# A change to a kernel

A Trainium2 kernel in Tile for eight cores. Each change is traced through the code before it is run; then its result is given, and at the end why.

## The inputs

From the reference program:

~~~python
kernel_name = 'mk_sandwich_d2_jaxref_r4_734202'
~~~

The reference program's inputs, by name, type and shape, before any split over the cores:

~~~text
L0_attn_x: bfloat16 [4, 1024, 256]
L0_attn_Wq: bfloat16 [256, 256]
L0_attn_Wk: bfloat16 [256, 256]
L0_attn_Wv: bfloat16 [256, 256]
L0_ffn_theta: bfloat16 [256, 256]
L0_ffn_phi: bfloat16 [256, 256]
L0_ffn_theta_noise: bfloat16 [256, 256]
L0_ffn_phi_noise: bfloat16 [256, 256]
L1_attn_w_qkv: bfloat16 [3, 16, 16, 256]
L1_attn_w_o: bfloat16 [256, 256]
L1_ffn_w1_w: bfloat16 [1024, 256]
L1_ffn_w1_s: bfloat16 [1024]
L1_ffn_w2_w: bfloat16 [1024, 256]
L1_ffn_w2_s: bfloat16 [1024]
L1_ffn_h1_w: bfloat16 [1024, 1024]
L1_ffn_h1_s: bfloat16 [1024]
L1_ffn_h2_w: bfloat16 [1024, 1024]
L1_ffn_h2_s: bfloat16 [1024]
L1_ffn_w3_w: bfloat16 [256, 1024]
L1_ffn_w3_s: bfloat16 [256]
~~~

## The kernel

This version passes the check below.

~~~python
import math
from contextlib import ExitStack
import ml_dtypes
import numpy as np
import concourse.bass as bass
import concourse.tile as tile
from concourse import mybir
BF = mybir.dt.bfloat16
F32 = mybir.dt.float32
ACT = mybir.ActivationFunctionType
ALU = mybir.AluOpType
AX = mybir.AxisListType
GROUPS = [list(range(8))]
LAG = 3
EPS = 1e-5
ALL8 = ("core_a", "core_b", "hbm")
def input_shard_spec():
    return {
        "L0_attn_x": (("core_a", "core_b"), None, None),
        "L1_ffn_w1_w": (ALL8, None),
        "L1_ffn_w2_w": (ALL8, None),
        "L1_ffn_h1_w": (ALL8, None),
        "L1_ffn_h2_w": (ALL8, None),
        "L1_ffn_w3_w": (None, ALL8),
        "L1_ffn_w1_s": (ALL8,),
        "L1_ffn_w2_s": (ALL8,),
        "L1_ffn_h1_s": (ALL8,),
        "L1_ffn_h2_s": (ALL8,),
    }
def const_table():
    t = np.zeros((2, 128, 192), np.float32)
    i = np.arange(128)
    q = np.arange(64)
    for j in range(2):
        ok = (i[None, :] <= i[:, None]) if j == 1 else (i[None, :] < i[:, None])
        t[j, :, 0:128] = np.where(ok, 0.0, -1e30)
        t[j, 0:64, 128:192] = q[:, None] <= q[None, :]
        t[j, 64:128, 128:192] = (q[:, None] <= q[None, :]) if j == 1 else (q[:, None] < q[None, :])
    return t.astype(ml_dtypes.bfloat16)
def static_table():
    t = np.zeros((128, 264), np.float32)
    i = np.arange(128)
    t[:, 0:128] = np.eye(128)
    t[:, 128:256] = np.where(i[None, :] <= i[:, None], 0.0, -1e30)
    t[:, 256:264] = i[:, None] // 16 == np.arange(8)[None, :]
    return t.astype(ml_dtypes.bfloat16)
def kernel(tc, ins, outs):
    nc = tc.nc
    out = outs[0]
    V, S, P, G, D = nc.vector, nc.scalar, nc.tensor, nc.gpsimd, nc.sync
    with (
        tc.sbuf_pool(name="cst", bufs=1) as cst,
        tc.sbuf_pool(name="wk", bufs=2) as wk,
        tc.psum_pool(name="ps", bufs=1) as ps,
    ):
        def psA(shape, dt=F32, name="pa"):
            return ps.tile(shape, dt, name=name, tag="pa", bufs=3)
        def psS(shape, dt=F32, name="pS"):
            return ps.tile(shape, dt, name=name, tag="pS", bufs=2)
        def copy(eng, out, in_):
            (eng.copy if eng is S else eng.tensor_copy)(out=out, in_=in_)
        jd = D.partition_id() % 2
        pid_v = V.partition_id()
        jv = pid_v % 2
        jp = P.partition_id() % 2
        jg = G.partition_id() % 2
        ctab = nc.inline_tensor(const_table(), name="ctab")
        stab = nc.inline_tensor(static_table(), name="stab")
        xb = cst.tile([128, 4, 2, 256], BF, name="xb", tag="g0")
        x_src = ins["L0_attn_x"][0].rearrange("(w p two) d -> p w two d", p=128, two=2)
        CS = cst.tile([128, 264], BF, name="CS")
        for w in range(2):
            D.dma_start(out=xb[:, 2 * w:2 * w + 2], in_=x_src[:, 2 * w:2 * w + 2])
            if w == 0:
                D.dma_start(out=CS[:], in_=stab[:])
        ang = [cst.tile([128, 2, 512], BF, name=f"ang{n}") for n in range(2)]
        D.dma_start(out=ang[1][:, 0], in_=ins["L0_ffn_phi"].rearrange("(b p) d -> p b d", p=128))
        D.dma_start(out=ang[1][:, 1], in_=ins["L0_ffn_phi_noise"].rearrange("(b p) d -> p b d", p=128))
        C = cst.tile([128, 192], BF, name="C")
        D.dma_start(out=C[:], in_=ctab[bass.ds(jd, 1)].rearrange("o p c -> (o p) c"))
        ident = CS[:, 0:128]
        mbias = [CS[:, 128:256], C[:, 0:128]]
        hmask = CS[:, 256:264]
        mask01 = C[:, 128:192]
        def load(nm, src, shape, eng, dt=BF):
            t = cst.tile(shape, dt, name=nm)
            eng.dma_start(out=t[:], in_=src)
            return t
        e0 = cst.tile([128, 4096], BF, name="e0", tag="hs1")
        e1 = cst.tile([128, 4096], BF, name="e1", tag="hs0")
        wqk_n = e1[:, 0:1024].rearrange("p (n b d) -> p n b d", n=2, b=2)
        S.dma_start(out=wqk_n[:, 0], in_=ins["L0_attn_Wq"].rearrange("(b p) d -> p b d", p=128))
        S.dma_start(out=wqk_n[:, 1], in_=ins["L0_attn_Wk"].rearrange("(b p) d -> p b d", p=128))
        S.dma_start(out=ang[0][:, 0], in_=ins["L0_ffn_theta"].rearrange("(b p) d -> p b d", p=128))
        S.dma_start(out=ang[0][:, 1], in_=ins["L0_ffn_theta_noise"].rearrange("(b p) d -> p b d", p=128))
        wv_n = load("wv_n", ins["L0_attn_Wv"].rearrange("(b p) d -> p b d", p=128), [128, 2, 256], S)
        wqkv_n = e1[:, 2048:3584].rearrange("p (b m) -> p b m", b=6)
        D.dma_start(out=wqkv_n, in_=ins["L1_attn_w_qkv"].rearrange("q h k m -> (q h k) m").rearrange("(b p) m -> p b m", p=128))
        wo_n = load("wo_n", ins["L1_attn_w_o"].rearrange("(b p) d -> p b d", p=128), [128, 2, 256], D)
        w12_n = cst.tile([128, 2, 256], BF, name="w12_n")
        D.dma_start(out=w12_n[:, 0], in_=ins["L1_ffn_w1_w"][:])
        D.dma_start(out=w12_n[:, 1], in_=ins["L1_ffn_w2_w"][:])
        h_n = cst.tile([128, 2, 1024], BF, name="h_n", tag="g1")
        D.dma_start(out=h_n[:, 0], in_=ins["L1_ffn_h1_w"][:])
        D.dma_start(out=h_n[:, 1], in_=ins["L1_ffn_h2_w"][:])
        sc_b = cst.tile([128, 6], BF, name="sc_b")
        D.dma_start(out=sc_b[:, 4:6], in_=ins["L1_ffn_w3_s"].rearrange("(b p) -> p b", p=128))
        w3_n = load("w3_n", ins["L1_ffn_w3_w"].rearrange("(b p) i -> p b i", p=128), [128, 2, 128], D)
        for n, k in enumerate(["w1_s", "w2_s", "h1_s", "h2_s"]):
            D.dma_start(out=sc_b[:, n:n + 1], in_=ins["L1_ffn_" + k].rearrange("(p b) -> p b", b=1))
        epsb = cst.tile([128, 1], F32, name="epsb")
        V.memset(epsb[:], EPS)
        floor = cst.tile([128, 1], F32, name="floor")
        V.memset(floor[:], 2.0 ** -60)
        csT = cst.tile([128, 2, 512], BF, name="csT")
        MAGIC = 12582912.0
        bia = cst.tile([128, 2], F32, name="bia")
        G.memset(bia[:, 0:1], 0.25)
        G.memset(bia[:, 1:2], MAGIC)
        S.preload_act_table_set("silu_and_others")
        def mean_var(src, mv):
            st = wk.tile([128, 6], F32, name="st", tag="st", bufs=8)
            V.bn_stats(out=st[:], in_=src)
            V.bn_aggr(out=mv, in_=st[:])
        def rstd_of(var, n, eps=True):
            r = wk.tile([128, n], F32, name="rstd", tag="rstd", bufs=8)
            S.activation(out=r[:], in_=var, func=ACT.Ln, bias=epsb[:] if eps else 0.0)
            S.activation(out=r[:], in_=r[:], func=ACT.Exp, scale=-0.5)
            return r
        def rstd_newton(var, n, eps=True, between=lambda n: None):
            v, y, t = (wk.tile([128, n], F32, name="nw" + c, tag="nw" + c, bufs=4) for c in "vyt")
            if eps:
                V.tensor_scalar(out=v[:], in0=var, scalar1=EPS, scalar2=None, op0=ALU.add)
                var = v[:]
            between(0)
            V.tensor_scalar(out=t[:].bitcast(mybir.dt.int32), in0=var.bitcast(mybir.dt.int32), scalar1=1, scalar2=None, op0=ALU.arith_shift_right)
            between(1)
            V.tensor_scalar(out=y[:].bitcast(mybir.dt.int32), in0=t[:].bitcast(mybir.dt.int32), scalar1=-1, scalar2=0x5F3759DF, op0=ALU.mult, op1=ALU.add)
            for i in range(2):
                between(2 + 3 * i)
                V.scalar_tensor_tensor(out=t[:], in0=y[:], scalar=-0.5, in1=y[:], op0=ALU.mult, op1=ALU.mult)
                between(3 + 3 * i)
                V.tensor_tensor(out=t[:], in0=t[:], in1=var, op=ALU.mult)
                between(4 + 3 * i)
                V.scalar_tensor_tensor(out=y[:], in0=t[:], scalar=1.5, in1=y[:], op0=ALU.add, op1=ALU.mult)
            return y
        def transpose_group(blocks, dst, eng):
            pt = psA([128, len(blocks), 128], BF, name="wtp")
            for i, b in enumerate(blocks):
                P.transpose(out=pt[:, i], in_=b, identity=ident)
            copy(eng, dst, pt[:])
        wqkT = e1[:, 1024:2048].rearrange("p (n b d) -> p n b d", n=2, b=2)
        A = cst.tile([128, 2, 256], BF, name="A")
        xn = e0[:, 0:2048].rearrange("p (w s d) -> p w s d", s=2, w=4)
        xnT = e0[:, 2048:4096].rearrange("p (k s q) -> p k s q", k=2, s=2)
        GT = cst.tile([128, 2, 512], BF, name="GT")
        xo = cst.tile([128, 4, 256], BF, name="xo")
        mv0 = [cst.tile([128, 4, 2], F32, name=f"mv0{h}") for h in range(2)]
        ta, tu = ([wk.tile([128, 512], F32, name=f"ang_{c}", tag="f2k", bufs=4) for _ in range(2)] for c in "au")
        def stat(hf, i):
            mean_var(xb[:, 2 * hf + i // 2, i % 2], mv0[hf][:, i])
        def norm(hf, r0):
            for i in range(4):
                V.tensor_scalar(out=xn[:, 2 * hf + i // 2, i % 2], in0=xb[:, 2 * hf + i // 2, i % 2],
                                scalar1=mv0[hf][:, i, 0:1], scalar2=r0[:, i:i + 1], op0=ALU.subtract, op1=ALU.mult)
        def xpose(hf):
            for s in range(2):
                transpose_group([xn[:, 2 * hf + w, s, 128 * k:128 * (k + 1)] for k in range(2) for w in range(2)],
                                xnT[:, :, s, 256 * hf:256 * hf + 256].rearrange("p k (w q) -> p k w q", w=2), S)
        def turns(n):
            S.activation(out=ta[n][:], in_=ta[n][:], func=ACT.Identity, scale=1.0 / (2 * math.pi), bias=bia[:, 0:1] if n == 0 else 0.0)
            S.activation(out=tu[n][:], in_=ta[n][:], func=ACT.Identity, bias=bia[:, 1:2])
        def gram(hf):
            for jb in range(2):
                pG = psA([128, 256], name="pG")
                for ib in range(2):
                    P.matmul(out=pG[:], lhsT=A[:, ib, 128 * jb:128 * (jb + 1)],
                             rhs=xnT[:, ib, bass.ds(jp, 1), 256 * hf:256 * (hf + 1)].rearrange("p o q -> p (o q)"), start=ib == 0, stop=ib == 1)
                copy(S if jb else V, GT[:, jb, 256 * hf:256 * (hf + 1)], pG[:])
        ET = mybir.EngineType
        with tc.manual_schedule(engines={ET.Activation, ET.Pool, ET.DVE, ET.PE}):
            for n in range(2):
                transpose_group([wqk_n[:, n, ib, 128 * db:128 * (db + 1)] for db in range(2) for ib in range(2)],
                                wqkT[:, n].rearrange("p a (b q) -> p (a b) q", b=2), S)
            for n in range(2):
                G.tensor_tensor(out=ta[n][:], in0=ang[n][:, 0], in1=ang[n][:, 1], op=ALU.add)
            G.tensor_copy(out=xo[:], in_=xb[:, :, bass.ds(jg, 1)].rearrange("p w o d -> p w (o d)"))
            for i in range(4):
                stat(0, i)
            r0 = rstd_newton(mv0[0][:, :, 1], 4, between=lambda n: stat(1, n // 2) if n % 2 == 0 and n < 8 else None)
            for ib in range(2):
                pA = psA([128, 256])
                for db in range(2):
                    P.matmul(out=pA[:], lhsT=wqkT[:, 0, db, 128 * ib:128 * (ib + 1)], rhs=wqkT[:, 1, db], start=db == 0, stop=db == 1)
                S.mul(out=A[:, ib], in_=pA[:], mul=1.0 / 16)
            turns(0)
            norm(0, r0)
            xpose(0)
            r1 = rstd_newton(mv0[1][:, :, 1], 4)
            norm(1, r1)
            turns(1)
            xpose(1)
            for n in range(2):
                V.scalar_tensor_tensor(out=ta[n][:], in0=tu[n][:], scalar=-MAGIC, in1=ta[n][:], op0=ALU.add, op1=ALU.subtract)
            S.activation(out=tu[0][:], in_=ta[0][:], func=ACT.Sin, scale=-6.283185)
            sin1 = S.activation(out=csT[:, :, 256:512], in_=ta[1][:].rearrange("p (b o) -> p b o", b=2), func=ACT.Sin, scale=-6.283185)
            G.tensor_scalar(out=csT[:, :, 0:256], in0=tu[0][:].rearrange("p (b o) -> p b o", b=2), scalar1=-1.0, scalar2=None, op0=ALU.add)
            S.preload_act_table_set("natural_log_exp_and_others")
            gram(0)
            gram(1)
            last_of = {e: [i for i in nc.cur_bb.bb.instructions if i.engine == e][-1] for e in (ET.Activation, ET.Pool, ET.DVE, ET.PE)}
        def centre(dst, src, eng, nm):
            for b in range(2):
                mv = cst.tile([128, 2], F32, name=f"cm_{nm}{b}")
                mean_var(src[b], mv[:])
                eng.tensor_scalar(out=dst[b], in0=src[b], scalar1=mv[:, 0:1], scalar2=None, op0=ALU.subtract)
        def post_ln(src, res, dst, var_extra=None, rstd=rstd_of, evac=False):
            mv = wk.tile([128, 2], F32, name="mv", tag="mv", bufs=8)
            mean_var(src, mv[:])
            if evac:
                e = wk.tile([128, 256], F32, name="evac", tag="z", bufs=3)
                S.copy(out=e[:], in_=src)
                src = e[:]
            if var_extra is not None:
                V.tensor_tensor(out=mv[:, 1:2], in0=mv[:, 1:2], in1=var_extra, op=ALU.add)
            r = rstd(mv[:, 1:2], 1, eps=var_extra is None)
            V.scalar_tensor_tensor(out=dst, in0=src, scalar=r[:], in1=res, op0=ALU.mult, op1=ALU.add)
        def pre_norm_T(x, dst, eng, rstd=rstd_of):
            mv = wk.tile([128, 2], F32, name="mvp", tag="mv", bufs=8)
            mean_var(x, mv[:])
            r = rstd(mv[:, 1:2], 1)
            xnb = wk.tile([128, 256], BF, name="xnb", tag="xnb", bufs=3)
            V.tensor_scalar(out=xnb[:], in0=x, scalar1=mv[:, 0:1], scalar2=r[:], op0=ALU.subtract, op1=ALU.mult)
            transpose_group([xnb[:, 128 * k:128 * (k + 1)] for k in range(2)], dst, eng)
        x2 = [cst.tile([128, 256], F32, name=f"x2_{t}") for t in range(4)]
        x2kv = [cst.tile([128, 2, 2, 2, 64], BF, name=f"x2kv{t}") for t in range(4)]
        xs = [cst.tile([128, 2, 128], BF, name=f"xs{t}") for t in range(4)]
        xall = [cst.tile([128, 8, 256], BF, name=f"xall{t}") for t in range(4)]
        def layer0(t):
            nk = 128 * (t + 1)
            sp = psS([128, 2, 512])
            for s in range(2):
                for k in range(2):
                    P.matmul(out=sp[:, s, 0:nk], lhsT=GT[:, k, 128 * t:128 * (t + 1)], rhs=xnT[:, k, s, 0:nk], start=k == 0, stop=k == 1)
                    if k == 0:
                        P.matmul(out=sp[:, s, nk - 128:nk], lhsT=ident, rhs=mbias[s], start=False, stop=False, skip_group_check=True)
            nm = wk.tile([128, 1], F32, name="nm", bufs=4)
            V.tensor_reduce(out=nm[:], in_=sp[:, :, 0:nk], axis=AX.XY, op=ALU.max, negate=True)
            yield
            pr = wk.tile([128, 2, 512], BF, name="pr")
            sm = wk.tile([128, 1], F32, name="sm", bufs=4)
            with tc.issue_after(sin1.ins):
                S.activation(out=pr[:, :, 0:nk], in_=sp[:, :, 0:nk], func=ACT.Exp, bias=nm[:], accum_out=sm[:])
            yield
            prT = wk.tile([128, 2, 4, 128], BF, name="prT")
            pt = psA([128, 2, 4, 128], BF, name="prt")
            for s in range(2):
                for w in range(t + 1):
                    P.transpose(out=pt[:, s, w], in_=pr[:, s, 128 * w:128 * (w + 1)], identity=ident)
            for s in range(2):
                copy(V if s else S, prT[:, s, 0:t + 1], pt[:, s, 0:t + 1])
            yield
            U = wk.tile([128, 2, 128], BF, name="U")
            pu = psA([128, 2, 128], name="pu")
            for db in range(2):
                for s in range(2):
                    for w in range(t + 1):
                        P.matmul(out=pu[:, db], lhsT=xn[:, w, s, 128 * db:128 * (db + 1)], rhs=prT[:, s, w],
                                 start=(s == 0 and w == 0), stop=(s == 1 and w == t))
            copy(S, U[:], pu[:])
            yield
            py = ps.tile([128, 256], F32, name="py", tag="pa", bufs=3)
            for db in range(2):
                P.matmul(out=py[:], lhsT=U[:, db], rhs=wv[:, db], start=db == 0, stop=db == 1)
            se = wk.tile([128, 1], F32, name="se", bufs=4)
            V.tensor_scalar(out=se[:], in0=sm[:], scalar1=sm[:], scalar2=EPS, op0=ALU.mult, op1=ALU.mult)
            x1 = wk.tile([128, 256], F32, name="x1", bufs=4)
            post_ln(py[:], xo[:, t], x1[:], var_extra=se[:], evac=True)
            yield
            x1T = wk.tile([128, 2, 128], BF, name="x1T", bufs=2)
            pre_norm_T(x1[:], x1T[:], S)
            yield
            pf = psS([128, 512], name="pf")
            for k in range(2):
                P.matmul(out=pf[:], lhsT=x1T[:, k], rhs=csT[:, k], start=k == 0, stop=k == 1)
            sq = wk.tile([128, 512], F32, name="sq", tag="f2k", bufs=4)
            S.activation(out=sq[:], in_=pf[:], func=ACT.Square)
            z = wk.tile([128, 256], F32, name="z", tag="z", bufs=3)
            G.tensor_tensor(out=z[:], in0=sq[:, 0:256], in1=sq[:, 256:512], op=ALU.add)
            S.activation(out=z[:], in_=z[:], func=ACT.Ln, bias=floor[:])
            S.activation(out=z[:], in_=z[:], func=ACT.Exp, scale=0.5)
            yield
            mv = wk.tile([128, 2], F32, name="mvz", tag="mv", bufs=8)
            mean_var(z[:], mv[:])
            r = rstd_of(mv[:, 1:2], 1)
            x2s = wk.tile([128, 256], F32, name="x2s", bufs=3)
            V.scalar_tensor_tensor(out=x2s[:], in0=z[:], scalar=r[:], in1=x1[:], op0=ALU.mult, op1=ALU.add)
            sh = wk.tile([128, 1], F32, name="sh", bufs=4)
            G.tensor_tensor(out=sh[:], in0=mv[:, 0:1], in1=r[:], op=ALU.mult)
            G.tensor_scalar(out=x2[t][:], in0=x2s[:], scalar1=sh[:], scalar2=None, op0=ALU.subtract)
            yield
            pre_norm_T(x2s[:], xs[t][:], S)
            with tc.collective(replica_groups=GROUPS, shared_outs=[xall[t][:]], sems=1, stream=f"xc{t}") as cc:
                inc = cc.remote_dma_broadcast_einops(
                    xall[t][:], xs[t][:].rearrange("p k q -> p (k q)"), remote_sem=cc.sems[0], repeat="R p f -> S p R f")
                cc.wait_inc(cc.sems[0], inc, acquire=[xall[t][:]])
            V.tensor_copy(out=x2kv[t][:, :, :, 0], in_=xs[t][:].rearrange("p k (b q) -> p k b q", b=2))
            yield
            V.tensor_copy(out=x2kv[t][:, :, :, 1],
                          in_=xall[t][:].rearrange("p (a j) f -> p a j f", j=2)[:, bass.ds(pid_v // 2, 1), bass.ds(1 - jv, 1)].rearrange("p a j (k b q) -> p (a j k) b q", k=2, b=2))
            yield
        wqkvT = cst.tile([128, 2, 768], BF, name="wqkvT")
        woT = cst.tile([128, 2, 256], BF, name="woT")
        wo_c = cst.tile([128, 2, 256], BF, name="wo_c")
        send = cst.tile([128, 22, 128], BF, name="send")
        wall = cst.tile([128, 8, 22, 128], BF, name="wall")
        w3_s = cst.tile([128, 2, 128], BF, name="w3_s")
        w3_c = cst.tile([128, 2, 128], BF, name="w3_c")
        def wtp(blocks, dst, eng):
            pt = ps.tile([128, len(blocks), 128], BF, name="wtp2", tag="acc", bufs=1)
            for i, b in enumerate(blocks):
                P.transpose(out=pt[:, i], in_=b, identity=ident)
            copy(eng, dst, pt[:])
        scf = cst.tile([128, 6], F32, name="scf")
        def weights():
            V.tensor_copy(out=scf[:], in_=sc_b[:])
            V.tensor_scalar(out=w12_n[:, 0], in0=w12_n[:, 0], scalar1=scf[:, 0:1], scalar2=None, op0=ALU.mult)
            V.tensor_scalar(out=w12_n[:, 1], in0=w12_n[:, 1], scalar1=scf[:, 1:2], scalar2=0.5, op0=ALU.mult, op1=ALU.mult)
            for n in range(2):
                V.tensor_scalar(out=h_n[:, n], in0=h_n[:, n], scalar1=scf[:, 2 + n:3 + n], scalar2=None, op0=ALU.mult)
            for k in range(2):
                wtp([wqkv_n[:, b, 128 * k:128 * (k + 1)] for b in range(6)], wqkvT[:, k].rearrange("p (b q) -> p b q", b=6), S if k else V)
                yield
            wtp([wo_n[:, b, 128 * k:128 * (k + 1)] for k in range(2) for b in range(2)],
                wo_c[:].rearrange("p k (b q) -> p (k b) q", b=2), S)
            centre([woT[:, b] for b in range(2)], [wo_c[:, b] for b in range(2)], G, "wo")
            yield
            wtp([w12_n[:, n, 128 * k:128 * (k + 1)] for n in range(2) for k in range(2)], send[:, 0:4], V)
            yield
            for n in range(2):
                wtp([h_n[:, n, 128 * k:128 * (k + 1)] for k in range(8)], send[:, 4 + 8 * n:12 + 8 * n], V if n else S)
                yield
            for b in range(2):
                S.activation(out=w3_s[:, b], in_=w3_n[:, b], func=ACT.Copy, scale=scf[:, 4 + b:5 + b])
            wtp([w3_s[:, b] for b in range(2)], w3_c[:], S)
            mv3 = cst.tile([128, 2], F32, name="mv3")
            mean_var(w3_c[:].rearrange("p b q -> p (b q)"), mv3[:])
            G.tensor_scalar(out=send[:, 20:22], in0=w3_c[:], scalar1=mv3[:, 0:1], scalar2=None, op0=ALU.subtract)
            yield
        late = tc.issue_after(last_of[ET.Pool])
        late.__enter__()
        hm = cst.tile([128, 8, 128], BF, name="hm")
        G.tensor_copy(out=hm[:], in_=hmask.unsqueeze(2).to_broadcast([128, 8, 128]))
        peh = [cst.tile([128, 8, 128], BF, name=f"peh{n}") for n in range(2)]
        for n in range(2):
            G.memset(peh[n][:], 0.0)
        kT = [cst.tile([128, 2, 2, 128], BF, name=f"kT{t}") for t in range(4)]
        va = [cst.tile([128, 2, 16, 17], BF, name=f"va{t}") for t in range(4)]
        for t in range(4):
            G.memset(va[t][:], 1.0)
        late.__exit__(None, None, None)
        x3 = [cst.tile([128, 256], F32, name=f"x3_{t}") for t in range(4)]
        x3T = [cst.tile([128, 2, 256], BF, name=f"x3T{t}") for t in range(2)]
        qms = {}
        last_exp = [None]
        def qkv_q(t):
            pq = psA([128, 2, 128], name="pq")
            for T in range(2):
                for k in range(2):
                    P.matmul(out=pq[:, T], lhsT=wqkvT[:, k, 128 * T:128 * (T + 1)], rhs=xs[t][:, k], start=k == 0, stop=k == 1)
            qs = wk.tile([128, 2, 128], BF, name="qs")
            V.tensor_scalar(out=qs[:], in0=pq[:], scalar1=0.25, scalar2=None, op0=ALU.mult)
            qms[t] = qm = wk.tile([128, 2, 8, 128], BF, name="qm")
            for T in range(2):
                (V if t < 2 else G).tensor_tensor(out=qm[:, T], in0=hm[:], in1=qs[:, T].unsqueeze(1).to_broadcast([128, 8, 128]), op=ALU.mult)
        def qkv_kv(t):
            e = S if t < 2 else V
            pk = psA([128, 2, 256], name="pk")
            for T in range(2):
                for k in range(2):
                    P.matmul(out=pk[:, T], lhsT=wqkvT[:, k, 256 + 128 * T:256 + 128 * (T + 1)],
                             rhs=x2kv[t][:, k].rearrange("p b s q -> p (b s q)"), start=k == 0, stop=k == 1)
            copy(e, kT[t][:].rearrange("p T b q -> p T (b q)"), pk[:])
            pv = psA([128, 2, 256], name="pv")
            for b in range(2):
                for k in range(2):
                    P.matmul(out=pv[:, b], lhsT=x2kv[t][:, k, b].rearrange("p s q -> p (s q)"), rhs=wqkvT[:, k, 512:768], start=k == 0, stop=k == 1)
            copy(e, va[t][:, :, :, 0:16], pv[:].rearrange("p b (h c) -> p b h c", c=16))
        def attend(t, acc, hooks):
            qm = qms[t]
            units = [(kb, T) for kb in range(2 * t + 2) for T in range(2)]
            pend = []
            def scores(kb, T):
                half = kb == 2 * t + 1
                q0 = 64 if half else 0
                sp = psS([128, 8, 128], name="sp")
                for g in range(2):
                    P.matmul(out=sp[:, 4 * g:4 * g + 4, q0:128], lhsT=kT[kb // 2][:, T, kb % 2],
                             rhs=qm[:, T, 4 * g:4 * g + 4, q0:128], start=True, stop=True)
                pe = peh[T] if half else wk.tile([128, 8, 128], BF, name="pe", bufs=4)
                last_exp[0] = S.activation(out=pe[:, :, q0:128], in_=sp[:, :, q0:128], func=ACT.Exp)
                if kb >= 2 * t:
                    V.tensor_tensor(out=pe[:, :, q0:q0 + 64], in0=pe[:, :, q0:q0 + 64],
                                    in1=mask01.unsqueeze(1).to_broadcast([128, 8, 64]), op=ALU.mult)
                return pe
            def values(kb, T, pe):
                for h in range(8):
                    P.matmul(out=acc[:, 8 * T + h], lhsT=pe[:, h], rhs=va[kb // 2][:, kb % 2, 8 * T + h],
                             start=kb == 0 and T == 0 and h == 0, stop=kb == 2 * t + 1, skip_group_check=True)
            for n, (kb, T) in enumerate(units):
                pend.append((kb, T, scores(kb, T)))
                if len(pend) > 1:
                    values(*pend.pop(0))
                if n in hooks:
                    hooks[n]()
                yield
            values(*pend.pop(0))
        def finish_a(t, acc):
            rc = wk.tile([128, 16], F32, name="rc")
            V.reciprocal(out=rc[:], in_=acc[:, :, 16])
            at = wk.tile([128, 16, 16], BF, name="at")
            V.tensor_tensor(out=at[:], in0=acc[:, :, 0:16], in1=rc[:].unsqueeze(2).to_broadcast([128, 16, 16]), op=ALU.mult)
            return at[:].rearrange("p h c -> p (h c)")
        def finish_b(t, atf, rstd=rstd_of):
            aT = wk.tile([128, 2, 128], BF, name="aT")
            transpose_group([atf[:, 128 * k:128 * (k + 1)] for k in range(2)], aT[:], V)
            po = psA([128, 256], name="po")
            for k in range(2):
                P.matmul(out=po[:], lhsT=aT[:, k], rhs=woT[:, k], start=k == 0, stop=k == 1)
            post_ln(po[:], x2[t][:], x3[t][:], rstd=rstd)
        def finish_c(t, rstd=rstd_of):
            pre_norm_T(x3[t][:], x3T[t // 2][:, :, 128 * (t % 2):128 * (t % 2) + 128], V, rstd=rstd)
        hs = [cst.tile([128, 8, 512], BF, name=f"h{n}", tag=f"hs{n % 2}") for n in range(1, 3)]
        hs.insert(0, None)
        def gate(rs, t0, t1, busy=False):
            n, m = 128 * (t1 - t0), len(rs)
            c0, q0 = 128 * t0, 128 * (t0 % 2)
            if busy:
                pp = [psA([128, m, n], name=f"p{i}") for i in (1, 2)]
            else:
                p12 = psS([128, 2, 512], name="p12")
                pp = [p12[:, i, 0:m * n].rearrange("p (m n) -> p m n", m=m) for i in range(2)]
            for i in range(2):
                for j, r in enumerate(rs):
                    for k in range(2):
                        P.matmul(out=pp[i][:, j], lhsT=wall[:, r, 2 * i + k], rhs=x3T[t0 // 2][:, k, q0:q0 + n], start=k == 0, stop=k == 1)
            a = wk.tile([128, m, n], F32, name="th", tag="f2k", bufs=4)
            S.activation(out=a[:], in_=pp[0][:], func=ACT.Tanh, scale=0.5)
            V.scalar_tensor_tensor(out=a[:], in0=a[:], scalar=1.0, in1=pp[0][:], op0=ALU.add, op1=ALU.mult)
            V.tensor_tensor(out=hs[0][:, rs[0]:rs[0] + m, c0:c0 + n], in0=pp[1][:], in1=a[:], op=ALU.mult)
        def hidden(n, rs, t0, t1):
            w, m = 128 * (t1 - t0), len(rs)
            c0 = 128 * t0
            ph = psS([128, m, w], name="ph")
            for j, r in enumerate(rs):
                for k in range(8):
                    P.matmul(out=ph[:, j], lhsT=wall[:, r, 4 + 8 * n + k], rhs=hs[n][:, k, c0:c0 + w], start=k == 0, stop=k == 7)
            return S.activation(out=hs[n + 1][:, rs[0]:rs[0] + m, c0:c0 + w], in_=ph[:], func=ACT.Gelu)
        def groups(n):
            return [list(range(i, i + n)) for i in range(0, 8, n)]
        N = rstd_newton
        tail = []
        def attn_main():
            qkv_q(0)
            qkv_q(1)
            qkv_kv(0)
            qkv_kv(1)
            yield
            prev = None
            for t in range(4):
                acc = ps.tile([128, 16, 17], F32, name="acc", tag="acc", bufs=1)
                hooks = {}
                if t == 1:
                    hooks[4] = lambda: (qkv_q(2), qkv_kv(2))
                if t == 2:
                    hooks[1] = lambda: (qkv_q(3), qkv_kv(3))
                if t:
                    b = 1 if t == 3 else 3
                    hooks[b] = lambda t=t, a=prev: finish_b(t - 1, a, rstd=N)
                    hooks[b + 2] = lambda t=t: finish_c(t - 1, rstd=N)
                if t == 3:
                    hs[0] = cst.tile([128, 8, 512], BF, name="h0", tag="hs0")
                    for i, rs in enumerate(groups(2)):
                        hooks[6 + 2 * i] = lambda rs=rs: gate(rs, 0, 2, busy=True)
                yield from attend(t, acc, hooks)
                prev = finish_a(t, acc)
            tail.append(prev)
        with ExitStack() as st:
            for i in last_of.values():
                st.enter_context(tc.issue_after(i))
            wv = cst.tile([128, 2, 256], BF, name="wv")
            centre([wv[:, b] for b in range(2)], [wv_n[:, b] for b in range(2)], G, "wv")
            wgen, agen = weights(), attn_main()
            first, second = [[layer0(t) for t in p] for p in ((0, 1), (2, 3))]
            n = 0
            while first or second:
                for g in first + (second if n >= LAG else []):
                    if next(g, g) is g:
                        (first if g in first else second).remove(g)
                n += 1
                if n <= 2 or n > 7:
                    next(wgen, None)
                if not first:
                    for _ in range(4):
                        next(agen)
            for _ in wgen:
                pass
        last_send = [i for i in nc.cur_bb.bb.instructions if 'RemoteDMA' in type(i).__name__ and i.engine == ET.Pool][-1]
        with tc.issue_after(last_send), tc.collective(replica_groups=GROUPS, shared_outs=[wall[:]], sems=1, stream="wc") as cc:
            inc = cc.remote_dma_broadcast_einops(
                wall[:].rearrange("p r b q -> p r (b q)"), send[:].rearrange("p b q -> p (b q)"), remote_sem=cc.sems[0], repeat="R p f -> S p R f")
            cc.wait_inc(cc.sems[0], inc, acquire=[wall[:]])
        for _ in agen:
            pass
        with tc.issue_after(last_exp[0].ins):
            S.preload_act_table_set("gelu_and_others")
        for i, rs in enumerate(groups(4)):
            gate(rs, 2, 3)
            if i == 0:
                finish_b(3, tail[0], rstd=N)
                finish_c(3, rstd=N)
        for rs in groups(2):
            hidden(0, rs, 0, 2)
        for rs in groups(4):
            gate(rs, 3, 4)
        for rs in groups(2):
            hidden(0, rs, 2, 4)
        gat = [cst.tile([128, 8, 256], BF, name=f"gat{t}", tag=f"g{t}") for t in range(4)]
        def last(t, rstd):
            pf = ps.tile([128, 256], F32, name="pf3", tag="acc", bufs=1)
            for k in range(8):
                P.matmul(out=pf[:], lhsT=hs[2][:, k, 128 * t:128 * (t + 1)], rhs=wall[:, k, 20:22].rearrange("p b q -> p (b q)"), start=k == 0, stop=k == 7)
            o = wk.tile([128, 256], BF, name="o", bufs=4)
            post_ln(pf[:], x3[t][:], o[:], rstd=rstd)
            with tc.collective(replica_groups=GROUPS, shared_outs=[gat[t][:]], sems=1, stream=f"gc{t}") as cc:
                inc = cc.remote_dma_broadcast_einops(gat[t][:], o[:], remote_sem=cc.sems[0], repeat="R p f -> S p R f")
                cc.wait_inc(cc.sems[0], inc, acquire=[gat[t][:]])
            dst = out.rearrange("b (w p two) d -> w p b two d", p=128, two=2)[t]
            (D if t % 2 == 0 else S).dma_start(out=dst, in_=gat[t][:].rearrange("p (b two) d -> p b two d", two=2))
        todo = []
        for t0, t1 in ((0, 2), (2, 3), (3, 4)):
            for i, rs in enumerate(groups(2 // (t1 - t0) * 2 if t1 - t0 == 1 else 2)):
                g = hidden(1, rs, t0, t1)
                if i == 0:
                    for t in todo:
                        last(t, rstd_newton)
            todo = range(t0, t1)
        with tc.issue_after(g.ins):
            S.preload_act_table_set("natural_log_exp_and_others")
        last(3, rstd_of)
~~~

## The check

Each version is built for the chip and then run in the instruction-level simulator with its race detector on. The run must end, and the outputs must be finite and agree with the reference within bounds. A version can fail by a data race, a semaphore race, a deadlock, NaN or inf, wrong values, a read of memory that it has not written, or a refusal by the build. The simulator fills memory that was never written with NaN and refuses most reads of bytes that still belong to an earlier tile. Tile gives a tile its slot at its first write; tiles of one tag take their slots in the order in which the code first writes them, while other ready work may be reordered; a deadlock over slots is found when the kernel is built.

## Change 1, to the kernel above

~~~diff
--- before.py
+++ after.py
@@ -178,6 +178,7 @@
                              rhs=xnT[:, ib, bass.ds(jp, 1), 256 * hf:256 * (hf + 1)].rearrange("p o q -> p (o q)"), start=ib == 0, stop=ib == 1)
                 copy(S if jb else V, GT[:, jb, 256 * hf:256 * (hf + 1)], pG[:])
         ET = mybir.EngineType
+        dummy = cst.tile([128, 2], F32, name="dummy")
         with tc.manual_schedule(engines={ET.Activation, ET.Pool, ET.DVE, ET.PE}):
             for n in range(2):
                 transpose_group([wqk_n[:, n, ib, 128 * db:128 * (db + 1)] for db in range(2) for ib in range(2)],
@@ -185,6 +186,7 @@
             for n in range(2):
                 G.tensor_tensor(out=ta[n][:], in0=ang[n][:, 0], in1=ang[n][:, 1], op=ALU.add)
             G.tensor_copy(out=xo[:], in_=xb[:, :, bass.ds(jg, 1)].rearrange("p w o d -> p w (o d)"))
+            V.memset(dummy[:, bass.ds(jv, 1)], 0.0)
             for i in range(4):
                 stat(0, i)
             r0 = rstd_newton(mv0[0][:, :, 1], 4, between=lambda n: stat(1, n // 2) if n % 2 == 0 and n < 8 else None)
@@ -488,6 +490,7 @@
         with ExitStack() as st:
             for i in last_of.values():
                 st.enter_context(tc.issue_after(i))
+            st.enter_context(tc.manual_schedule(engines={ET.DVE}))
             wv = cst.tile([128, 2, 256], BF, name="wv")
             centre([wv[:, b] for b in range(2)], [wv_n[:, b] for b in range(2)], G, "wv")
             wgen, agen = weights(), attn_main()
@@ -498,7 +501,7 @@
                     if next(g, g) is g:
                         (first if g in first else second).remove(g)
                 n += 1
-                if n <= 2 or n > 7:
+                if n <= 2 or n >= 5:
                     next(wgen, None)
                 if not first:
                     for _ in range(4):
~~~

### Trace

1. The hunks, in order.
 - Hunk 1 adds a `cst` tile `dummy`, [128, 2] F32, with 8 bytes per partition.
 - Hunk 2 adds `V.memset(dummy[:, bass.ds(jv, 1)], 0.0)` inside the first manual block, before `stat(0, 0)`.
 - Hunk 3 puts the main loop's Vector instructions under `manual_schedule`, so they run in the order written.
 - Hunk 4 moves `wgen` turns from n<=2 or n>7 to n<=2 or n>=5. This touches PSUM tag "acc" (bufs=1), `send`, `woT` and `w3_c`.

2. Is the memset legal, and does anything read a column it leaves unwritten? `jv = pid_v % 2` is a Vector value, 0 or 1, so the slice is column 0 or 1. It starts at byte 0 or 4, and an fp32 SBUF operand needs a multiple of 4, as the Trainium skill states under SBUF operand alignment. No line reads `dummy`. Its neighbours on Vector, `stat(0, i)`, touch `xb`, `st` and `mv0`. `last_of[ET.DVE]` is still the last Vector instruction of that block, the `copy` in `gram(1)`.

3. Loop timing, with round = n after increment. `layer0` yields ten times and is exhausted at its eleventh call. t=0,1 start in round 1 and end in round 11. t=2,3 start in round 4 (n=3 >= LAG) and end in round 14. `first` is empty from round 11, so `agen` gets four calls in each of rounds 11 to 14.

4. `weights` yields seven times. Before the change its turns fell in rounds 1, 2, 8, 9, 10, 11, 12. Now they fall in 1, 2, 5, 6, 7, 8, 9, with the end in round 10.

5. Can "acc" form a cycle with an in-order Vector queue? In the old order, the round 12 `wtp([w3_s...])` would follow attention's `acc`, first written in round 11 by `values`. `mean_var(w3_c...)` would then stand on Vector ahead of `V.reciprocal(... acc ...)`, which the release of that slot needs. That would be a cycle. In the new order all "acc" transposes and their copies precede round 11, so this cycle is absent.

6. What about `acc` itself from t to t+1? attend(0) takes calls 2 to 5. Call 6 runs the last `values`, then `finish_a(0)`, then unit 0 of t=1. The t=1 tile is first written at unit 1, after the reciprocal and multiply have been written. `at` (bufs=2) is consumed by `finish_b` one t later.

7. Does any other tag need a release by a later Vector instruction?
 - "pS" (2): both `sp` of rounds 1 and 4 are consumed by Exp in rounds 2 and 5. `pf` in rounds 7 and 10 is consumed in the same turn, and attention starts in round 11.
 - "pa" (3): each tile is evacuated in the turn that writes it. `py` is read by bn_stats and `S.copy` in `post_ln`.
 - "z" (3): z0, z1 are written in round 7 and read by Vector in round 8 before the evac tiles of t=2,3, since `first` is stepped first.
 - `pr`, `prT`, `U`, `x1T` (2): each lives one round, and the next pair comes three rounds later.
 - `x2s` (3): two live in rounds 8 to 9, two more in 11 to 12.
 - `x1` (4): one per t.
 - "mv", "st", "rstd": used within one turn.
 - `qm` (2): qm2 is written at unit 4 of t=1, after qm0's last use. qm3 is written at unit 1 of t=2, after attend(1).
 Every predecessor's accesses lie earlier in the text.

8. Are data dependencies backward anywhere? `qkv_kv(2)` runs at unit 4 of t=1, call 10, in round 13. `x2kv[2]` half 1 is the tenth turn of t=2, also round 13, and generators step before `agen`. `qkv_kv(3)` falls in round 14. `woT` is built in round 5 and first used in round 13. `wqkvT` is built in rounds 1 and 2.

9. Can an in-order Vector wait on `xall` lock cores together? The copy of `xall[0]` is in round 10. Each core's send needs `xs[0]` from round 9, whose Vector instructions stand earlier on its own Vector queue. No send needs a Vector instruction placed after the matching wait, and `xall[t]` are four distinct tiles.

10. Do the weights still see their inputs? `scf` and the scaled `w12_n`, `h_n` are written in the first turn. `w3_s` is written in the same turn as its transpose. Moving turns changes no value. `send` is complete by round 9, before the "wc" broadcast that reads it.

11. Weighing: the riskiest point is the in-order Vector queue against the single "acc" slot. `if n <= 2 or n >= 5` closes it by ending the weights before attention's `acc`. How the builder mixes the ordered block with Vector instructions outside it is unseen. The forecast is that it passes.

Verdict before the run: it passes the check (chance of passing: 82 in 100).

### Result

The version passed the check.

## Why change 1 passed

A near version deadlocked:

~~~text
concourse.bass_interp.DeadlockException: Deadlock detected!
Tile wtp2_927 (needed by I-928, InstMatmult from kernel.py::324) is waiting for a slot of tag 'acc' of pool 'ps' (bufs=1); all of that tag's slots are held by acc_853.
Tile pe_1036 (needed by I-1037, InstActivation from kernel.py::403) is waiting for a slot of tag 'pe' (without tag= or offset=, a tile's tag is its name) of pool 'wk' (bufs=4); all of that tag's slots are held by pe_965, pe_970, pe_983, pe_998.
Tile sp_1105 (needed by I-1106, InstMatmult from kernel.py::400) is waiting for a slot of tag 'pS' of pool 'ps' (bufs=2); all of that tag's slots are held by sp_1033, sp_1069.
[cut]
~~~

From that version to this one:

~~~diff
--- before.py
+++ after.py
@@ -502,5 +502,5 @@
                         (first if g in first else second).remove(g)
                 n += 1
-                if n <= 2 or n > 7:
+                if n <= 2 or n >= 5:
                     next(wgen, None)
                 if not first:
~~~

The place most likely to break is the single slot of tag `acc` (`bufs=1`), shared by `wtp` and attention's accumulator, once `st.enter_context(tc.manual_schedule(engines={ET.DVE}))` keeps Vector in written order.

In the near version, `if n <= 2 or n > 7:` gives `weights` its turns in rounds 1, 2, 8, 9, 10, 11 and 12. Attention starts in round 11 and first writes `acc` there. The round 12 turn then writes `wtp([w3_s[:, b] for b in range(2)], w3_c[:], S)`, which must wait for that slot. `mean_var(w3_c[:]...)` depends on it and stands on Vector ahead of `V.reciprocal(out=rc[:], in_=acc[:, :, 16])`, which the release of `acc` needs. Neither can go first.

The message prints the first half of this: `wtp2_927` waits, and `acc_853` holds the slot. The message does not say which transpose `wtp2_927` is, but the code does: the `w3_s` one is the only `wtp` written after attention's first `acc` tile. The stalled `pe` and `sp` tiles fit attention backing up behind it.

With `n >= 5` the turns are rounds 1, 2, 5, 6, 7, 8 and 9, so the last `wtp2` tile is evacuated before attention begins. The slot rule comes from the check's description, and the cycle from the code and the message.

On a chip. No chip run of this version is shown, and a pass in the simulator leaves that open.

The trace in hindsight. Steps 4 and 5 decided it: they counted the weight turns under both conditions and derived the cycle whose `acc` wait the near version's message prints. The pass settles the doubt left in step 11, how the builder combines the ordered Vector block with Vector instructions outside it, which had rested on unseen behaviour. It also settles step 7's slot list, which skipped tag `pe`, one of the tags in the message. That tag's tiles are freed by `values` one unit later, and their Vector masking stands in the turn that writes them.

To carry over. When an engine is put under a manual order, check every one-slot tag shared by two interleaved generators: the instructions that release one tile must stand, on that engine, before any instruction that depends on the next tile of the tag.
